# A change to a kernel

A Trainium2 kernel in raw Bass for eight cores. Each change is traced through the code before it is run; then its result is given, and at the end why.

## The inputs

From the reference program:

~~~python
kernel_name = 'mk_decoder_preln_d2_seqx_r8_a4bdd4'
~~~

The reference program's inputs, by name, type and shape, before any split over the cores:

~~~text
x: float32 [128, 64, 128]
ctx_1024: float32 [128, 64, 128]
mask_BxSxS2_ff0: float32 [128, 64, 64]
L0_attn_Wq: float32 [128, 128]
L0_attn_bq: float32 [128]
L0_attn_Wk: float32 [128, 128]
L0_attn_bk: float32 [128]
L0_attn_Wv: float32 [128, 128]
L0_attn_bv: float32 [128]
L0_attn_Wo: float32 [128, 128]
L0_attn_bo: float32 [128]
L0_attn_phase: float32 [16, 3]
L0_attn_threshold: float32 []
L0_attn_temperature: float32 []
L0_ffn_gate_w: float32 [8, 128]
L0_ffn_gate_b: float32 [8]
L0_ffn_w1: float32 [8, 256, 128]
L0_ffn_b1: float32 [8, 256]
L0_ffn_w3: float32 [8, 256, 128]
L0_ffn_b3: float32 [8, 256]
L0_ffn_w2: float32 [8, 128, 128]
L0_ffn_b2: float32 [8, 128]
L0_ffn_sw1: float32 [256, 128]
L0_ffn_sb1: float32 [256]
L0_ffn_sw3: float32 [256, 128]
L0_ffn_sb3: float32 [256]
L0_ffn_sw2: float32 [128, 128]
L0_ffn_sb2: float32 [128]
L1_attn_basis_w: float32 [64, 128]
L1_attn_core: float32 [64, 64]
L1_attn_head_residual: float32 [16, 64, 64]
L1_attn_v_w: float32 [128, 128]
L1_attn_v_b: float32 [128]
L1_attn_o_w: float32 [128, 128]
L1_attn_o_b: float32 [128]
L1_xattn_ln_g: float32 [128]
L1_xattn_ln_b: float32 [128]
L1_xattn_cln_g: float32 [128]
L1_xattn_cln_b: float32 [128]
L1_xattn_Wq: float32 [128, 1024]
L1_xattn_Wkv: float32 [128, 128]
L1_xattn_Wout: float32 [1024, 128]
L1_xattn_W1: float32 [128, 1024]
L1_xattn_W2: float32 [512, 128]
L1_ffn_w12: float32 [8, 512, 128]
L1_ffn_w3: float32 [8, 128, 256]
L1_ffn_gate_w: float32 [8, 128]
~~~

## The kernel

This version passes the check below. Parts that the changes do not touch are left out, as marked.

~~~python
import math
from contextlib import ExitStack, contextmanager
import concourse.bass as bass
from concourse import mybir
F32 = mybir.dt.float32
F32R = mybir.dt.float32r
ALU = mybir.AluOpType
ACT = mybir.ActivationFunctionType
AX = mybir.AxisListType
CORES = 8
WHOLE_BATCH, S, D = 128, 64, 128
B = WHOLE_BATCH // CORES
TOK = B * S
P = 128
TILE = 2 * S
NT = TOK // TILE
ST = 512
JT = ST // TILE
H = 16
HD = D // H
HK = H * S
# ... lines 22 to 25 left out
def apart(eng, sem):
    eng.sem_inc(sem, 1)
# ... lines 28 to 41 left out
        def sb(part, shape, dtype=F32):
            return ctx.enter_context(nc.sbuf_tensor(f"{name}_{part}", shape, dtype))
# ... lines 44 to 54 left out
    def then(instruction, before=False):
# ... lines 56 to 67 left out
def each(ticks, fn, later=0):
    return [(tick + later, 1, lambda _, k=k: fn(k)) for k, tick in enumerate(ticks)]
# ... lines 70 to 74 left out
def layer_norm(sb, sems, name, n, twice=False):
# ... lines 76 to 78 left out
    stats_done, moments_done, inverting, shift_done, power_set, apart_dve, apart_pool = sems(*(
# ... lines 80 to 131 left out
def first_layer(nc, io, kept, early):
    with phase(nc, "one") as (sb, ps, sem, sems, open_block):
        HP, W = H // 2, HD + 1
        E, EX, Y, R, RING, UP_RING = 8, 9, 10, 3, 5, 6
# ... lines 136 to 139 left out
        ident, wq, wk, wv, wo = (project_w[:, n * P:(n + 1) * P] for n in range(5))
        bq, bk, bv = (project_w[:, 5 * P + n:5 * P + n + 1] for n in range(3))
        head_mask = project_w[:, 5 * P + 3:5 * P + 3 + HP]
        x, q_all, vblock, scored, e, bias = kept.x, early.q_all, early.vblock, early.scored, early.e, early.bias
# ... lines 144 to 164 left out
        inv_t, bound, least, warm = (sb(n, [P, 1]) for n in ("inv_t", "bound", "least", "warm"))
        bv_wide, brow, bo = sb("bv_wide", [P, P]), sb("brow", [P, D]), project_w[:, 5 * P + 3 + HP:5 * P + 3 + HP + D]
        r_memory = sb("r_memory", [P, 2 * ST])
# ... lines 168 to 174 stand in the diff
        up_b, down_b = sb("up_b", [P, EX, 4]), sb("down_b", [P, D])
        not_first = sb("not_first", [P, JT * E])
        xnT, xnT_high, xnT_low = kept.xnT, kept.xnT_high, kept.xnT_low
        LR = S
        core, core_t = (kept.latent_w[:, n * LR:(n + 1) * LR] for n in range(2))
        heads = kept.latent_w[:, 2 * LR:].rearrange("r (h s) -> r h s", s=LR)
        basis_t = kept.weights[:, SECOND_W[0]:sum(SECOND_W[:2])]
# ... lines 182 to 184 left out
        cw = sb("cw", [P, NT, EX])
        bank = ps("bank", [P, 8, ST])
        S_BANK, PT_BANK, O_BANK, T_BANK, Q_BANK, K_BANK = 0, 2, 4, 5, 6, 7
        Y_BANK, R_BANK = Q_BANK, K_BANK
        H_BANK, EXPERT_BANK, FRONT_BANK, C_BANK = 0, 5, 7, O_BANK
        s_ps = bank[:, S_BANK:S_BANK + 2, :].rearrange("p b t -> p (b t)")
        pt_ps = bank[:, PT_BANK:PT_BANK + 2, :].rearrange("p b t -> p (b t)")
# ... lines 192 to 198 left out
        up_in = [sem(f"up_in{g}") for g in range(EX // R)]
        step, angles_done, sines, cleared = sems("step", "angles_done", "sines", "cleared")
        warm_set, warmed, bound_ready, factors_ready, mask_done, mask_parted_high, mask_parted_low, xn_dve = sems(
# ... lines 202 to 215 left out
        up_high_ready, up_low_ready, h_done, first_ready, product_ready, gate_clamped, linear_clamped, gated_ready, hidden_ready, expert_done, weighed_ready, added = sems(
# ... lines 217 to 222 left out
        apart_pool, apart_dve, same_set = sems("apart_pool", "apart_dve", "same_set")
# ... lines 224 to 227 left out
        scale = HD ** -0.5
        BODY, LATER, ADD_LATER = 10, 3, 4
        LOGITS = (BODY, BODY + 5)
        MIX = (BODY + 4, BODY + EX + 4)
        BY_DVE, BY_ACT, BY_POOL = (range(0, 4), range(0, 1)), (range(4, 5), range(1, 5)), (range(5, HP), range(5, HP))
        COMBINE, NEXT, ASK = 2, BODY + EX + ADD_LATER, BODY + 2 * EX
# ... lines 234 to 238 left out
        late = lambda tick, fn: ((tick, JT + 1, fn), (tick + JT + 2, NT - JT - 1, lambda k: fn(JT + 1 + k)))
# ... lines 240 to 243 left out
        def output_of(m):
            s, ei = divmod(m, EX)
# ... lines 246 to 255 left out
        def _(sp):
# ... lines 257 to 261 left out
            sp.dma_start(kept.latent_w[:, :], io["latent_w"][:, :]).then_inc(latent_in, 16)
# ... lines 263 to 268 left out
            for g in range(EX // R):
                if g >= UP_RING // R:
                    sp.wait_ge(up_low_ready, (g + 1) * R - UP_RING)
                at = g * R % UP_RING
                sp.dma_start(up[:, at:at + R, :, :], io["up0"][:, g * R:(g + 1) * R, :, :]).then_inc(up_in[g], 16)
# ... lines 274 to 277 left out
            sp.dma_start(kept.weights[:, :], io["second_w"][:, :]).then_inc(next_in, 16)
        @block.gpsimd
        def _(pool):
# ... lines 281 to 287 left out
                last = pool.memset(vblock[c * S:(c + 1) * S, :, :, c * W + HD:c * W + W], 1.0)
            last.then_inc(cleared, 1)
            pool.wait_ge(cleared, 2)
# ... lines 291 to 297 stand in the diff
                apart(pool, apart_pool)
                for h in BY_POOL[s]:
                    last = pool.tensor_scalar(kblock[:, h, half(s)], k_all[:, half(s)], head_mask[:, h:h + 1], 0.0, ALU.mult, ALU.add)
                last.then_inc(spread_pool, 1)
            def bias_rows(s):
                pool.wait_ge(brow_ready, 1)
                apart(pool, apart_pool)
                pool.wait_ge(xn_ready, s + 1)
                apart(pool, apart_pool)
                if s == 0:
                    pool.wait_ge(xn_dve, 1)
                    apart(pool, apart_pool)
                rows = x[:, s * JT:(s + 1) * JT, :]
                pool.tensor_tensor(rows, rows, brow[:, None, :].broadcast_to([P, JT, D]), ALU.add).then_inc(rows_biased, 1)
            def part_rows(i):
                pool.wait_ge(front_high, i + 1)
                apart(pool, apart_pool)
                pool.wait_ge(front_ready, i + 1)
# ... lines 316 to 322 stand in the diff
                    wait(pool, added, n)
                    rows = x[:, (n // Y) * JT:(n // Y + 1) * JT, :]
                    pool.tensor_tensor(rows, weighed[:, n % RING], rows, ALU.add).then_inc(added, 1)
            sums = kept.sums[:, :].rearrange("p (h s) -> p h s", s=LR)
            mean, by_half = kept.mean[:, :], lambda hf: heads[:, hf * HP:(hf + 1) * HP, :]
            COMBINED = (
# ... lines 329 to 332 left out
                (lambda: pool.tensor_tensor(core, core, core_t, ALU.add),
                 lambda: pool.tensor_scalar(core, core, 0.5, 0.0, ALU.mult, ALU.add),
                 lambda: pool.tensor_tensor(core, core, mean, ALU.subtract),
                 lambda: pool.tensor_scalar(core, core, 1.0 / H, 0.0, ALU.mult, ALU.add)),
                (lambda: pool.tensor_tensor(heads, heads, core[:, None, :].broadcast_to([P, H, LR]), ALU.add),))
            def combine(k):
                at = sum(len(steps) for steps in COMBINED[:k])
                if k == 0:
                    pool.wait_ge(latent_in, 16)
                for n, step_of in enumerate(COMBINED[k]):
                    if at + n:
                        pool.wait_ge(latent_step, at + n)
                    step_of().then_inc(latent_step, 1)
            spread_keys(0)
            at_ticks(pool, (6 + JT - 1, 1, lambda _: part_rows(JT - 1)), (5, NT, lambda i: expert_invert(pool, i)),
# ... lines 348 to 354 stand in the diff
            def mask_sums():
                pe.wait_ge(factors_ready, 1)
                for hf in range(2):
                    for c in range(2):
                        rows = slice(hf * S, hf * S + TERMS)
                        last = pe.matmul(s_ps[c * S:(c + 1) * S, hf * ST:(hf + 1) * ST], of_query[rows, :],
                                         factors[rows, :, :].rearrange("p h s -> p (h s)"), start=True, stop=True, tile_position=(hf * S, c * S))
                last.then_inc(mask_done, 1)
            def turn_rows(s):
# ... lines 364 to 367 left out
                for j in range(JT):
                    last = pe.transpose(bank[:, T_BANK, j * P:(j + 1) * P], xn0[:, s * JT + j, :], ident)
# ... lines 370 to 377 left out
            def project_values(s):
                for b in range(B // 2):
                    for c in range(2):
                        last = pe.matmul(bank[c * S:(c + 1) * S, PT_BANK + s, b * S:(b + 1) * S],
                                         xnT0[:, s, b * S:(b + 1) * S], by_pair(wv)[:, :, c, :], start=True, stop=True, tile_position=(0, c * S))
                last.then_inc(v_done, 1)
            def scores(i):
                if i % JT == 0:
                    s = i // JT
                    pe.wait_ge(q_ready, s + 1)
                    for spread in (spread_dve, spread_act, spread_pool):
# ... lines 389 to 396 stand in the diff
                    for hf in range(2):
                        rows = slice(hf * S, (hf + 1) * S)
                        last = pe.matmul(s_ps[b * S:(b + 1) * S, hf * ST:(hf + 1) * ST], q_all[rows, at],
                                         kblock[rows, :, at], start=True, stop=False, tile_position=(hf * S, b * S))
                if i == 0:
# ... lines 402 to 409 stand in the diff
                    pe.matmul(bank[:, into, :], kept.same[:, :], kept.same[:, None, :].broadcast_to([P, 4, P]), start=True, stop=True)
            def busy_after_scores(_):
                pe.wait_ge(shifted_ready, NT)
                stay_busy(S_BANK, 4)
            def turn_weights(i):
# ... lines 415 to 418 left out
                for g in range(HP):
                    last = pe.transpose(pt_ps[:, g * P:(g + 1) * P], e[:, i % 2, g * P:(g + 1) * P], ident)
# ... lines 421 to 443 left out
            def turn_outputs(i):
# ... lines 445 to 447 left out
                pe.transpose(bank[:, T_BANK, i % JT * P:(i % JT + 1) * P], ao[:, i, :], ident).then_inc(ao_done, 1)
# ... lines 449 to 454 left out
            def turn_front(i):
# ... lines 456 to 460 left out
                pe.transpose(bank[:, FRONT_BANK, i % JT * P:(i % JT + 1) * P], xn[:, i % 2, :], ident).then_inc(front_done, 1)
# ... lines 462 to 475 left out
            def hidden_products(m):
                s, ei = divmod(m, EX)
                if ei == 0:
                    pe.wait_ge(front_low, (s + 1) * JT)
                if s == 0:
                    pe.wait_ge(up_low_ready, ei + 1)
# ... lines 482 to 484 left out
                for b in range(4):
                    if b % 2 == 0:
                        wait(pe, first_ready, 2 * m + b // 2 - 1)
# ... lines 488 to 524 left out
            def ask(k):
                if k == 0:
                    pe.wait_ge(latent_step, LATENT_STEPS)
                    pe.wait_ge(next_keys, 1)
                    pe.wait_ge(first_ready, 4 * EX)
                    pe.wait_ge(product_ready, 4 * EX)
# ... lines 531 to 533 left out
                for hf in range(2):
                    n, at = 2 * k + hf, slice(hf * S, (hf + 1) * S)
                    for c in range(2):
                        last = pe.matmul(bank[c * S:(c + 1) * S, H_BANK + n % 4, :], heads[at, n + c * HP, :], kept.keys[at, half(0)],
                                         start=True, stop=True, tile_position=(hf * S, c * S))
                last.then_inc(ask_done, 1)
            mask_sums()
            pe.wait_ge(project_in, 16)
# ... lines 542 to 548 stand in the diff
                     (3, JT, turn_outputs), (1, NT, turn_weights), (3 + JT, JT, lambda k: turn_outputs(JT + k)),
                     (3, NT, project_outputs), (2, NT, weigh_values), *late(6, turn_front), (2, 2, turn_context),
                     *each(LOGITS[1:], lambda _: gate_logits(1)), *each(MIX, turn_mix),
                     (NEXT + 3, 1, turn_next), (NEXT + 4, 1, keys_next),
                     (BODY + LATER, 2 * EX - 1, outputs), (ASK + 1, 1, lambda _: outputs(2 * EX - 1)),
                     (ASK, 2, lambda k: [ask(2 * k + n) for n in range(2)]), (NT, BODY - NT, busy_after_scores))
            pe.wait_ge(c_ready, 2)
            stay_busy(C_BANK, 8)
        @block.vector
        def _(dve):
# ... lines 559 to 564 left out
            def reduce_angles():
# ... lines 566 to 569 left out
                then(dve.tensor_tensor(angles[:, :, :], phases, quarters[:, :, None].broadcast_to([P, 2, HH]), ALU.add))
                then(dve.tensor_scalar(turns[:, :, :], angles[:, :, :], 1 / (2 * math.pi), MAGIC, ALU.mult, ALU.add))
                then(dve.tensor_scalar(turns[:, :, :], turns[:, :, :], MAGIC, None, ALU.subtract))
# ... lines 573 to 577 left out
            def mask_factors():
                dve.wait_ge(sines, 1)
                then(dve.tensor_tensor(pair[:, :], angles[:, 0, :], angles[:, 1, :], ALU.mult))
                dve.tensor_tensor(factors, of_key[:, None, :].broadcast_to([P, HH, S]), pair[:, :, None].broadcast_to([P, HH, S]),
                                  ALU.mult).then_inc(factors_ready, 1)
            def temperature():
                then(dve.tensor_scalar(inv_t[:, :], tmp, 1e-6, None, ALU.add))
                then(dve.reciprocal(inv_t[:, :], inv_t[:, :]))
# ... lines 586 to 592 stand in the diff
                dve.tensor_scalar(k_all[:, half(s)], bank[:, K_BANK, :], bk, None, ALU.add).then_inc(k_ready, 1)
            def spread_keys(s):
                dve.wait_ge(k_ready, s + 1)
                for h in BY_DVE[s]:
                    last = dve.tensor_scalar(kblock[:, h, half(s)], k_all[:, half(s)], head_mask[:, h:h + 1], None, ALU.mult)
                last.then_inc(spread_dve, 1)
            def shift(i):
                dve.wait_ge(s_done, i + 1)
                dve.tensor_reduce(top[:, i % 2, :], by_head(s_ps), axis=AX.X, op=ALU.max).then_inc(topped, 1)
                dve.wait_ge(topped, i + 1)
                wait(dve, e_ready, i - 1)
                dve.tensor_tensor(by_head(scored[:, i % 2, :]), by_head(s_ps), top[:, i % 2, :, None].broadcast_to([P, H, S]), ALU.subtract)\
                    .then_inc(shifted_ready, 1)
            def normalise(i):
# ... lines 607 to 609 left out
                dve.tensor_tensor(ao[:, i, :].rearrange("p (h d) -> p h d", d=HD), o_ps[:, :, 0:HD],
                                  inv[:, i % 2, :, None].broadcast_to([P, H, HD]), ALU.mult).then_inc(out_ready, 1)
            def bias_row(_):
                dve.wait_ge(brow_done, 1)
                dve.tensor_tensor(brow[:, :], bank[:, O_BANK, 0:D], bo, ALU.add).then_inc(brow_ready, 1)
# ... lines 615 to 623 stand in the diff
                dve.tensor_tensor(row(i), bank[:, Y_BANK, i % JT * P:(i % JT + 1) * P], row(i), ALU.add).then_inc(x1_ready, 1)
                dve.wait_ge(x1_ready, i + 1)
                cross_measure(dve, row, i)
# ... lines 627 to 669 left out
            def products(m):
                ei = m % EX
                for hf in range(2):
                    dve.wait_ge(first_ready, 2 * m + hf + 1)
# ... lines 674 to 699 left out
            def queries_next(n):
                dve.wait_ge(ask_done, n // 2 + 1)
                dve.tensor_scalar(kept.qT[:, n * ST:(n + 1) * ST], bank[:, H_BANK + n % 4, :], LR ** -0.5, None, ALU.mult).then_inc(ask_dve, 1)
# ... lines 703 to 712 left out
            dve.tensor_scalar(bqs[:, :], bq, scale, None, ALU.mult).then_inc(bias_scaled, 1)
            dve.wait_ge(x_in[1], 16)
            norm_measure(dve, row, 1)
            dve.tensor_copy(bv_wide[:, :], bv.broadcast_to([P, P])).then_inc(wide_ready, 1)
            keys(0)
# ... lines 718 to 728 stand in the diff
        def _(act):
            row = lambda t: x[:, t, :]
            def normalise(s):
# ... lines 732 to 735 left out
            def normalise_front(i):
                wait(act, front_done, i - 1)
                expert_apply(act, lambda t: xn[:, t % 2, :], row, i, rows_ready)
            def evacuate_rows(s):
                act.wait_ge(t_done, s + 1)
                act.activation(xnT0[:, s, :], bank[:, T_BANK, :], ACT.Copy).then_inc(xnT_ready, 1)
# ... lines 742 to 744 left out
            def queries(s):
                act.wait_ge(bias_scaled, 1)
                act.wait_ge(q_done, s + 1)
                act.activation(q_all[:, half(s)], bank[:, Q_BANK, :], ACT.Identity, bias=bqs[:, 0:1], scale=scale).then_inc(q_ready, 1)
            def values(s):
                act.wait_ge(cleared, 2)
                act.wait_ge(v_done, s + 1)
                for c in range(2):
                    into, products = values_of(s, c)
                    last = act.activation(into, products, ACT.Copy)
                last.then_inc(values_ready, 1)
            def spread_keys(s):
                act.wait_ge(k_ready, s + 1)
                for h in BY_ACT[s]:
                    last = act.activation(kblock[:, h, half(s)], k_all[:, half(s)], ACT.Copy, scale=head_mask[:, h:h + 1])
                last.then_inc(spread_act, 1)
            def keys(s):
                act.wait_ge(k_done, s + 1)
                act.activation(k_all[:, half(s)], bank[:, K_BANK, :], ACT.Identity, bias=bk).then_inc(k_ready, 1)
            def mask_sigmoids():
                act.wait_ge(mask_done, 1)
                act.wait_ge(bound_ready, 1)
                act.activation(bias[:, :], s_ps, ACT.Sigmoid, bias=bound[:, 0:1], scale=inv_t[:, 0:1]).then_inc(sines, 1)
            def mask_logarithms():
                act.wait_ge(sines, 2)
# ... lines 770 to 776 stand in the diff
                act.activation(e[:, i % 2, :], scored[:, i % 2, :], ACT.Exp).then_inc(e_ready, 1)
            def evacuate_weights(i):
                act.wait_ge(pt_done, i + 1)
                wait(act, o_done, i - 1)
                act.activation(pt[:, i % 2, :], pt_ps, ACT.Copy).then_inc(pt_ready, 1)
            def square_context(s):
                act.wait_ge(ctx_in, 2 * 16)
                act.activation(r[:, s, :], r[:, s, :], ACT.Square).then_inc(squared, 1)
            def evacuate_context(s):
                act.wait_ge(r_done, s + 1)
                act.activation(rT[:, s * JT:(s + 1) * JT, :].rearrange("p t d -> p (t d)"), bank[:, R_BANK, :], ACT.Copy)\
                    .then_inc(rT_ready, 1)
            def evacuate_outputs(i):
                act.wait_ge(ao_done, i + 1)
                act.activation(aoT[:, tile(i)], bank[:, T_BANK, i % JT * P:(i % JT + 1) * P], ACT.Copy).then_inc(aoT_ready, 1)
            def front(i):
                act.wait_ge(front_done, i + 1)
                turned = bank[:, FRONT_BANK, i % JT * P:(i % JT + 1) * P]
                act.activation(xnT_high[:, tile(i)], turned, ACT.Copy).then_inc(front_high, 1)
                act.activation(xnT[:, tile(i)], turned, ACT.Copy).then_inc(front_ready, 1)
            def part_up(ei):
                act.wait_ge(up_in[ei // R], 16)
                act.activation(up_high[:, ei].rearrange("p b f -> p (b f)"), up[:, ei % UP_RING].rearrange("p b f -> p (b f)"), ACT.Copy)\
                    .then_inc(up_high_ready, 1)
            def route_exponentials(s):
                act.wait_ge(route, s * ROUTE + EXP_INPUT)
                act.activation(ex[:, :, :], shifted[:, :, :], ACT.Exp).then_inc(exped, 1)
            def evacuate_mix(s):
                act.wait_ge(c_done, s + 1)
                wait(act, expert_done, (s - 1) * Y + BIASED + 1)
                act.activation(cwT[0:EX, :], bank[0:EX, C_BANK, :], ACT.Copy, scale=ALPHA).then_inc(c_ready, 1)
            def body(m):
                ei = m % EX
                act.wait_ge(moe_in, 5 * 16)
                for hf in range(2):
                    act.wait_ge(h_done, 4 * m + 2 * hf + 1)
                    wait(act, product_ready, 2 * (m - R) + hf + 1)
                    act.activation(first[:, m % R, hf, :], bank[:, H_BANK + 2 * hf, :], ACT.Identity,
                                   bias=up_b[:, ei, 2 * hf:2 * hf + 1]).then_inc(first_ready, 1)
                if m:
                    gate(m - 1)
            def gate(m):
                act.wait_ge(gate_clamped, m + 1)
                wait(act, hidden_ready, m - R + 1)
                act.activation(gated[:, m % R, :], prod[:, m % R, 0, :], ACT.Silu, scale=ALPHA).then_inc(gated_ready, 1)
            def weigh(m):
                for n in outputs_with(m):
# ... lines 824 to 831 left out
                    else:
                        for j in range(JT):
                            last = act.activation(weighed[:, n % RING, j, :], product[:, j, :], ACT.Copy,
                                                  scale=cw[:, s * JT + j, y:y + 1])
# ... lines 836 to 838 left out
            def evacuate_next(_):
# ... lines 840 to 842 left out
                act.activation(xnT[:, half(0)], bank[:, NEXT_BANK, :], ACT.Copy).then_inc(next_rows, 1)
            def evacuate_keys(_):
                act.wait_ge(next_keys_done, 1)
                act.activation(kept.keys[:, half(0)], bank[:, NEXT_BANK, :], ACT.Copy).then_inc(next_keys, 1)
            def queries_next(n):
                act.wait_ge(ask_done, n // 2 + 1)
                act.activation(kept.qT[:, n * ST:(n + 1) * ST], bank[:, H_BANK + n % 4, :], ACT.Copy, scale=LR ** -0.5).then_inc(ask_act, 1)
# ... lines 850 to 859 left out
            queries(0)
            spread_keys(0)
            part_mask()
# ... lines 863 to 873 stand in the diff
    with phase(nc, "two") as (sb, ps, sem, sems, open_block):
        HP, W, KV, C, E = H // 2, HD + 1, 64, 4, 8
        RING, UP_RING, UP_GROUP = 3, 4, 2
        x, xn, xnT, xnT_high, xnT_low = kept.x, kept.xn, kept.xnT, kept.xnT_high, kept.xnT_low
        ident, basis_t, wv, wo, wkv, bo, bv, gain, offset, cgain, coffset = (
            kept.weights[:, sum(SECOND_W[:n]):sum(SECOND_W[:n + 1])] for n in range(len(SECOND_W)))
        bv_wide, brow, warm = sb("bv_wide", [P, P]), sb("brow", [P, D]), sb("warm", [P, 1])
        w_high, w_low, keys_all = kept.w_high, kept.w_low, kept.keys
        heads = kept.latent_w[:, 2 * S:].rearrange("r (h s) -> r h s", s=S)
        query_memory = kept.qT
        qT = carve(query_memory, 0, 2, HP, ST)
        first, hidden = carve(query_memory, 0, RING, 2, ST), carve(query_memory, RING * 2 * ST, RING, 2, ST)
        scored, e = (sb(n, [P, 2, HK]) for n in ("scored", "e"))
        top, total, inv = (sb(n, [P, 2, H]) for n in ("top", "total", "inv"))
        with ExitStack() as latent_only:
            early = lambda part, shape: latent_only.enter_context(nc.sbuf_tensor(f"two_{part}", shape, F32))
            vblock = early("vblock", [P, B, HP, 2 * W])
            causal, pt, wq = early("causal", [P, HK]), early("pt", [P, 2, HK]), early("wq", [P, HP, P])
        up_high, up_low = (sb(n, [P, E, 4, P], F32R) for n in ("up_high", "up_low"))
        ptx = sb("ptx", [P, 2, HP, TILE])
        ao_memory = sb("ao_memory", [P, 2 * TOK])
        ao, aoT, up = carve(ao_memory, 0, NT, D), carve(ao_memory, TOK, TOK), carve(ao_memory, 0, UP_RING, 4, P)
# ... lines 896 to 913 left out
        S_BANK, PT_BANK, O_BANK, T_BANK, CONTEXT_BANK, YX_BANK, FRONT_BANK = 0, 2, 4, 5, 6, 6, 7
        FEED_BANKS, DOWN_BANK, H_BANK, EXPERT_BANK, LOGIT_BANK = (2, 4, 2, 4, 0, 0, 0, 0), (4, 0), 0, 4, (5, 6)
        s_ps, pt_ps = two_banks(S_BANK), two_banks(PT_BANK)
# ... lines 917 to 944 left out
        rows_ready, last_done, last_high, last_ready, last_low, logits_done, route, exped, cw_ready, up_high_ready, \
            up_low_ready, h_done, first_ready, hidden_ready, expert_done, added = sems(
                "rows_ready", "last_done", "last_high", "last_ready", "last_low", "logits_done", "route", "exped", "cw_ready",
                "up_high_ready", "up_low_ready", "h_done", "first_ready", "hidden_ready", "expert_done", "added")
        apart_pool, apart_dve = sems("apart_pool", "apart_dve")
# ... lines 950 to 952 left out
        WIDE, BODY, LATER = 11, 22, 2
        ASK = (((2, range(0, 4)), (3, range(4, HP))), ((8, range(HP, HP + 2)), (9, range(HP + 2, HP + 4)), (10, range(HP + 4, 2 * HP))),
# ... lines 955 to 957 left out
        LOGITS = (BODY + 1, BODY + 5)
# ... lines 959 to 970 left out
        ASK_BANKS = (5, 6, 7, 5, 6, 7, 5, 6) + (0, 1, 0, 1, 2, 3, 0, 1) + (5, 6, 7, 5, 6, 7, 5, 6)
# ... lines 972 to 974 left out
        def query_of(n):
            s, k = (n // HP + 1) % 2, n % HP
            scale, product = KV ** -0.5, bank[:, ASK_BANKS[n], :]
# ... lines 978 to 1003 left out
        def _(sp):
# ... lines 1005 to 1012 left out
            for g in range(E // UP_GROUP):
                if g >= UP_RING // UP_GROUP:
                    sp.wait_ge(up_low_ready, (g + 1) * UP_GROUP - UP_RING)
                at = g * UP_GROUP % UP_RING
                sp.dma_start(up[:, at:at + UP_GROUP], io["up1"][:, g * UP_GROUP:(g + 1) * UP_GROUP, :, :]).then_inc(up_in[g], 16)
# ... lines 1018 to 1026 left out
        def _(pool):
# ... lines 1028 to 1040 left out
            def shift(i):
                pool.wait_ge(topped, i + 1)
                apart(pool, apart_pool)
                pool.tensor_tensor(by_head(scored[:, i % 2, :]), by_head(scored[:, i % 2, :]), wide(top[:, i % 2, :]),
                                   ALU.subtract).then_inc(shifted_ready, 1)
# ... lines 1046 to 1053 left out
            def part_front(i, high, ready, low):
# ... lines 1055 to 1058 left out
                pool.tensor_tensor(xnT_low[:, tile(i)], xnT[:, tile(i)], xnT_high[:, tile(i)].bitcast(F32), ALU.subtract).then_inc(low, 1)
            part_last = lambda i: part_front(i, last_high, last_ready, last_low)
            def shift_wide(i):
                pool.wait_ge(topx, i + 1)
                apart(pool, apart_pool)
                pool.tensor_tensor(by_head(scored[:, i % 2, :]), by_head(scored[:, i % 2, :]), wide(top[:, i % 2, :]),
                                   ALU.subtract).then_inc(shiftx_ready, 1)
# ... lines 1066 to 1076 left out
        def _(pe):
            def stay_busy(into, count):
                for _ in range(count):
                    pe.matmul(bank[:, into, :], kept.same[:, :], kept.same[:, None, :].broadcast_to([P, 4, P]), start=True, stop=True)
# ... lines 1081 to 1162 left out
            def turn_outputs(i):
# ... lines 1164 to 1167 left out
                pe.transpose(bank[:, T_BANK, of_half(i)], ao[:, i, :], ident).then_inc(ao_done, 1)
            def project_outputs(i):
                pe.wait_ge(aoT_ready, i + 1)
                pe.matmul(bank[:, T_BANK, of_half(i)], aoT[:, tile(i)], wo, start=True, stop=True).then_inc(y_done, 1)
# ... lines 1172 to 1192 left out
            def turn_again(i):
# ... lines 1194 to 1198 left out
                pe.transpose(bank[:, FRONT_BANK, of_half(i)], xn[:, i, :], ident).then_inc(front_done, 1)
# ... lines 1200 to 1262 left out
            def turn_last(i):
# ... lines 1264 to 1268 left out
                pe.transpose(bank[:, FRONT_BANK, of_half(i)], xn[:, i, :], ident).then_inc(last_done, 1)
# ... lines 1270 to 1276 left out
            def hidden_products(m):
                s, ei = divmod(m, E)
                if ei == 0:
                    pe.wait_ge(last_low, (s + 1) * JT)
                if s == 0:
                    pe.wait_ge(up_low_ready, ei + 1)
# ... lines 1283 to 1285 left out
                for b in range(4):
                    if b % 2 == 0:
                        wait(pe, first_ready, 2 * m + b // 2 - 1)
# ... lines 1289 to 1316 left out
        def _(dve):
            row = lambda t: x[:, t, :]
            def part_weights(_):
                dve.wait_ge(w_parted_high, 1)
                dve.tensor_tensor(w_low[:, :, :].rearrange("p g c -> p (g c)"), wq[:, :, :].rearrange("p g c -> p (g c)"),
                                  w_high[:, :, :].rearrange("p g c -> p (g c)").bitcast(F32), ALU.subtract).then_inc(w_parted_low, 1)
            def values(s):
                dve.wait_ge(v_done, s + 1)
                into, products = values_of(s, 0)
                dve.tensor_copy(into, products).then_inc(v_dve, 1)
            def queries(n):
                dve.wait_ge(q_done, n + 1)
                if n >= HP and n % HP < 2:
                    dve.wait_ge(s_done, n // HP * JT)
                into, products, scale, _ = query_of(n)
                dve.tensor_scalar(into, products, scale, None, ALU.mult).then_inc(q_dve, 1)
            def add_bias(i):
# ... lines 1334 to 1337 left out
                dve.tensor_tensor(scored[:, i % 2, :], s_ps, causal[:, :], ALU.add).then_inc(added_bias, 1)
                dve.wait_ge(added_bias, i + 1)
                dve.tensor_reduce(top[:, i % 2, :], by_head(scored[:, i % 2, :]), axis=AX.X, op=ALU.max).then_inc(topped, 1)
            def normalise(i):
# ... lines 1342 to 1344 left out
                dve.tensor_tensor(ao[:, i, :].rearrange("p (h d) -> p h d", d=HD), o_ps[:, :, 0:HD],
                                  inv[:, i % 2, :, None].broadcast_to([P, H, HD]), ALU.mult).then_inc(out_ready, 1)
# ... lines 1347 to 1349 left out
            def residual(i):
                dve.wait_ge(y_done, i + 1)
                dve.wait_ge(rows_biased, i // JT + 1)
                dve.tensor_tensor(row(i), bank[:, T_BANK, of_half(i)], row(i), ALU.add).then_inc(x4_ready, 1)
# ... lines 1354 to 1360 left out
            def part_w1(_):
                dve.wait_ge(w1_high_ready, 1)
                dve.tensor_tensor(w1_low[:, :], w1, w1_high[:, :].bitcast(F32), ALU.subtract).then_inc(w1_low_ready, 1)
# ... lines 1364 to 1407 left out
            def part_up(ei):
                if ei == 0:
                    early_used(dve)
                dve.wait_ge(up_high_ready, ei + 1)
                dve.tensor_tensor(up_low[:, ei], up[:, ei % UP_RING], up_high[:, ei].bitcast(F32), ALU.subtract).then_inc(up_low_ready, 1)
# ... lines 1413 to 1441 left out
            def products(m):
                for hf in range(2):
                    dve.wait_ge(first_ready, 2 * m + hf + 1)
# ... lines 1445 to 1448 left out
            def add(m):
                s, ei = divmod(m, E)
# ... lines 1451 to 1462 left out
            dve.tensor_copy(bv_wide[:, :], bv.broadcast_to([P, P])).then_inc(wide_ready, 1)
# ... lines 1464 to 1471 left out
        def _(act):
# ... lines 1473 to 1481 left out
            def evacuate_rows(_):
                act.wait_ge(t_done, 1)
                act.activation(xnT[:, half(1)], bank[:, T_BANK, :], ACT.Copy).then_inc(row_ready, 1)
# ... lines 1485 to 1488 left out
            def keys(_):
                act.wait_ge(k_done, 1)
                act.activation(keys_all[:, half(1)], bank[:, O_BANK, :], ACT.Copy).then_inc(k_ready, 1)
            def values(s):
                act.wait_ge(v_done, s + 1)
                into, products = values_of(s, 1)
                act.activation(into, products, ACT.Copy).then_inc(v_act, 1)
            def queries(n):
                act.wait_ge(q_done, n + 1)
                if n >= HP and n % HP < 2:
                    act.wait_ge(s_done, n // HP * JT)
                into, products, scale, _ = query_of(n)
                act.activation(into, products, ACT.Copy, scale=scale).then_inc(q_act, 1)
            def exponentials(i):
# ... lines 1503 to 1505 left out
            def evacuate_weights(i):
                act.wait_ge(pt_done, i + 1)
                wait(act, o_done, i - 1)
                act.activation(pt[:, i % 2, :], pt_ps, ACT.Copy).then_inc(pt_ready, 1)
            def evacuate_outputs(i):
                act.wait_ge(ao_done, i + 1)
                act.activation(aoT[:, tile(i)], bank[:, T_BANK, of_half(i)], ACT.Copy).then_inc(aoT_ready, 1)
            def evacuate_context(s):
                act.wait_ge(c_done, s + 1)
                act.activation(cnT[:, half(s)], bank[:, CONTEXT_BANK, :], ACT.Identity, bias=coffset, scale=cgain).then_inc(c_ready, 1)
            def context_keys(s):
                act.wait_ge(kx_done, s + 1)
                act.activation(context_k[:, half(s)], bank[:, CONTEXT_BANK, :], ACT.Copy).then_inc(kx_ready, 1)
# ... lines 1519 to 1522 left out
            def front(i):
# ... lines 1524 to 1528 left out
                act.activation(xnT_high[:, tile(i)], turned, ACT.Identity, bias=offset, scale=gain).then_inc(front_high, 1)
                act.activation(xnT[:, tile(i)], turned, ACT.Identity, bias=offset, scale=gain).then_inc(front_ready, 1)
            def last_front(i):
# ... lines 1532 to 1536 left out
                act.activation(xnT_high[:, tile(i)], turned, ACT.Copy).then_inc(last_high, 1)
                act.activation(xnT[:, tile(i)], turned, ACT.Copy).then_inc(last_ready, 1)
            def part_w1(_):
                act.wait_ge(feed_in, 2 * 16)
                act.activation(w1_high[:, :], w1, ACT.Copy).then_inc(w1_high_ready, 1)
            def tangents(n):
                act.wait_ge(feed_done, 2 * n + 1)
                wait(act, feed_ready, n - 1)
                act.activation(gated[:, n % 2, :], bank[:, FEED_BANKS[n], :], ACT.Tanh, scale=0.5).then_inc(tangents_ready, 1)
# ... lines 1546 to 1551 left out
            def evacuate_wide(i):
# ... lines 1553 to 1556 left out
                act.activation(ptx[:, i % 2], pt_ps.rearrange("p (g t) -> p g t", t=TILE), ACT.Copy).then_inc(ptx_ready, 1)
            def outputs_wide(i):
# ... lines 1559 to 1562 left out
                act.activation(oT.rearrange("p g b s -> p b g s"), bank[:, O_BANK:O_BANK + 2, :].rearrange("p b (g s) -> p b g s", s=S),
                               ACT.Copy).then_inc(oT_ready, 1)
            def part_up(ei):
                act.wait_ge(up_in[ei // UP_GROUP], 16)
                act.activation(up_high[:, ei].rearrange("p b f -> p (b f)"), up[:, ei % UP_RING].rearrange("p b f -> p (b f)"), ACT.Copy)\
                    .then_inc(up_high_ready, 1)
            def route_exponentials(s):
                act.wait_ge(route, s * ROUTE + EXP_INPUT)
                act.activation(ex[:, :, :], shifted[:, :, :], ACT.Tanh, scale=0.5).then_inc(exped, 1)
            def body(m):
                for hf in range(2):
# ... lines 1574 to 1577 left out
                    act.activation(first[:, m % RING, hf, :], bank[:, H_BANK + 2 * hf, :], ACT.Silu).then_inc(first_ready, 1)
# ... lines 1579 to 1592 left out
def build(nc, io):
    io["stored_out"] = [nc.alloc_semaphore(name=f"out_stored{u}") for u in range(2)]
    with ExitStack() as whole:
        def keep(part, shape, dtype=F32):
            return whole.enter_context(nc.sbuf_tensor(f"kept_{part}", shape, dtype))
        kept, early = Buffers(), Buffers()
        kept.x, kept.xnT = keep("x", [P, NT, D]), keep("xnT", [P, TOK])
        kept.xnT_high, kept.xnT_low = (keep(n, [P, TOK], F32R) for n in ("xnT_high", "xnT_low"))
        kept.latent_w, kept.mean, kept.sums = (keep(n, [P, w]) for n, w in (("latent_w", 2 * S + H * S), ("mean", S), ("sums", H * S // 2)))
        kept.same = keep("same", [P, P], F32R)
# ... lines 1603 to 1608 left out
        kept.qT, kept.xn, kept.keys = keep("qT", [P, 2 * H // 2 * ST]), keep("xn", [P, NT, D]), keep("keys", [P, TOK])
        kept.w_high, kept.w_low = (keep(n, [P, H // 2, P], F32R) for n in ("w_high", "w_low"))
        kept.weights = keep("weights", [P, sum(SECOND_W)])
        kept.mask, _ = keep("mask", [P, NT, S]), keep("rest_of_attention", [P, S])
# ... lines 1613 to 1629 left out
    which = np.full((S, 2), -1)
# ... lines 1631 to 1698 left out
        for core in range(CORES):
# ... lines 1700 to 1705 left out
~~~

## The check

Each version is built for the chip and then run in the instruction-level simulator with its race detector on. The run must end, and the outputs must be finite and agree with the reference within bounds. A version can fail by a data race, a semaphore race, a deadlock, NaN or inf, wrong values, a read of memory that it has not written, or a refusal by the build. The simulator fills memory that was never written with NaN and refuses most reads of bytes that still belong to an earlier tile.

## Change 1, to the kernel above

~~~diff
--- before.py
+++ after.py
@@ -168,7 +168,7 @@
         r = carve(r_memory, 0, 2, ST)
         crossed, xn, cwT = carve(r_memory, 0, 2, D), carve(r_memory, 2 * D, 2, D), carve(r_memory, ST, ST)
         decay, rT = sb("decay", [P, ST]), sb("rT", [P, NT, D])
-        mask_high, mask_low = (sb(n, [P, HK], F32R) for n in ("mask_high", "mask_low"))
+        mask_parts = sb("mask_parts", [P, HK], F32R)
         up = sb("up", [P, UP_RING, 4, P])
         up_high, up_low = (sb(n, [P, EX, 4, P], F32R) for n in ("up_high", "up_low"))
         gate, gate_b = sb("gate", [P, E]), sb("gate_b", [P, E])
@@ -291,7 +291,8 @@
             pool.memset(cw[:, :, 0:1], 1 / ALPHA).then_inc(cw_set, 1)
             norm_invert_first(pool)
             pool.wait_ge(project_in, 16)
-            pool.tensor_copy(kept.same[:, :], ident).then_inc(same_set, 1)
+            pool.tensor_tensor(kept.same[:, :].rearrange("p (c s) -> p c s", s=S), ident[:, None, 0:S].broadcast_to([P, 2, S]),
+                               ident[:, None, S:P].broadcast_to([P, 2, S]), ALU.add).then_inc(same_set, 1)
             norm_invert(pool, 1)
             def spread_keys(s):
                 pool.wait_ge(k_ready, s + 1)
@@ -316,7 +317,14 @@
                 apart(pool, apart_pool)
                 pool.tensor_tensor(xnT_low[:, tile(i)], xnT[:, tile(i)], xnT_high[:, tile(i)].bitcast(F32), ALU.subtract)\
                     .then_inc(front_low, 1)
+            def part_up(ei):
+                pool.wait_ge(up_high_ready, ei + 1)
+                apart(pool, apart_pool)
+                pool.tensor_tensor(up_low[:, ei], up[:, ei % UP_RING], up_high[:, ei].bitcast(F32), ALU.subtract).then_inc(up_low_ready, 1)
             def add(m):
+                if m + ADD_LATER < 2 * EX:
+                    pool.wait_ge(first_ready, 2 * (m + ADD_LATER) + 1)
+                    apart(pool, apart_pool)
                 for n in outputs_with(m):
                     pool.wait_ge(weighed_ready, n + 1)
                     apart(pool, apart_pool)
@@ -348,7 +356,7 @@
                      (2, 1, lambda _: spread_keys(1)),
                      (3, NT, lambda i: cross_invert(pool, i)), *late(6, lambda i: i == JT - 1 or part_rows(i)),
                      *each((2, 5), bias_rows), (BODY + ADD_LATER, 2 * EX - LAST, add), (NEXT, 2, lambda k: next_invert(pool, k)),
-                     (COMBINE, len(COMBINED), combine))
+                     (4, UP_RING, part_up), (BODY + 2, EX - UP_RING, lambda k: part_up(UP_RING + k)), (COMBINE, len(COMBINED), combine))
             pool.wait_ge(next_in, 16)
         @block.tensor
         def _(pe):
@@ -389,8 +397,6 @@
                         pe.wait_ge(spread, s + 1)
                 if i == 0:
                     pe.wait_ge(sines, 2)
-                if i == 0:
-                    pe.wait_ge(same_set, 1)
                 wait(pe, shifted_ready, i)
                 for b in range(2):
                     at = slice(i * TILE + b * S, i * TILE + (b + 1) * S)
@@ -402,8 +408,7 @@
                     pe.wait_ge(mask_parted_low, 1)
                 for hf in range(2):
                     columns = slice(hf * ST, (hf + 1) * ST)
-                    pe.matmul(s_ps[:, columns], kept.same[:, :], mask_high[:, columns], start=False, stop=False)
-                    last = pe.matmul(s_ps[:, columns], kept.same[:, :], mask_low[:, columns], start=False, stop=True)
+                    last = pe.matmul(s_ps[:, columns], kept.same[:, :], mask_parts[:, columns], start=False, stop=True)
                 last.then_inc(s_done, 1)
             def stay_busy(into, count):
                 for _ in range(count):
@@ -542,7 +547,10 @@
             turn_rows(0)
             project_keys(0)
             project_queries(0)
+            pe.wait_ge(same_set, 1)
+            stay_busy(T_BANK, 3)
             turn_rows(1)
+            stay_busy(PT_BANK, 4)
             at_ticks(pe, (0, NT, scores), (0, 1, lambda _: project_keys(1)), (0, 1, lambda _: [project_values(s) for s in range(2)]),
                      (1, 1, lambda _: project_queries(1)), (1, 1, bias_row), *each(LOGITS[:1], gate_logits),
                      (BODY, 2 * EX, hidden_products), (NT, BODY - NT, busy_after_scores),
@@ -586,7 +594,7 @@
                 dve.tensor_scalar(bound[:, :], thr, inv_t[:, 0:1], -1.0, ALU.mult, ALU.mult).then_inc(bound_ready, 1)
             def part_mask():
                 dve.wait_ge(mask_parted_high, 1)
-                dve.scalar_tensor_tensor(out=mask_low[:, :], in0=bias[:, :], scalar=0.3, in1=mask_high[:, :].bitcast(F32),
+                dve.scalar_tensor_tensor(out=mask_parts[S:P, :], in0=bias[S:P, :], scalar=0.3, in1=mask_parts[S:P, :].bitcast(F32),
                                          op0=ALU.mult, op1=ALU.subtract).then_inc(mask_parted_low, 1)
             def keys(s):
                 dve.wait_ge(k_done, s + 1)
@@ -615,9 +623,6 @@
             def run_context(s):
                 dve.wait_ge(squared, s + 1)
                 dve.tensor_tensor_scan(r[:, s, :], decay[:, :], r[:, s, :], 0.0, ALU.mult, ALU.add).then_inc(r_ready, 1)
-            def part_up(ei):
-                dve.wait_ge(up_high_ready, ei + 1)
-                dve.tensor_tensor(up_low[:, ei], up[:, ei % UP_RING], up_high[:, ei].bitcast(F32), ALU.subtract).then_inc(up_low_ready, 1)
             def residual(i):
                 dve.wait_ge(y_done, i + 1)
                 dve.wait_ge(rows_biased, i // JT + 1)
@@ -718,11 +723,10 @@
             spread_keys(0)
             part_mask()
             at_ticks(dve, (3, NT, normalise), *each(LOGITS[:1], route_scores), (BODY, 2 * EX, products), (5, NT, cross), (0, NT, shift),
-                     (BODY - 3, 3, lambda k: [part_up(UP_RING * k // 3 + n) for n in range(UP_RING // 3)]), (3, NT, residual),
+                     (3, NT, residual),
                      (2, 1, lambda _: spread_keys(1)), (1, 1, bias_row), (0, 2, run_context),
                      *each(LOGITS[1:], lambda _: route_scores(1)), *each(LOGITS[:1], route_pick), *each(LOGITS[:1], route_mix, 1),
                      *each(LOGITS[1:], lambda _: route_pick(1), 2), *each(LOGITS[1:], lambda _: route_mix(1), 3),
-                     (BODY + 3, EX - UP_RING, lambda k: part_up(UP_RING + k)),
                      (NEXT, 2, measure_next), (ASK, 1, lambda _: multiply(2 * EX - 1)), (ASK, 2, lambda k: [queries_next(HP // 2 * k + n) for n in (1, 3)]),
                      (ASK + 1, LAST, lambda k: add_last(2 * Y - LAST + k)))
         @block.scalar
@@ -770,7 +774,7 @@
                 act.activation(bias[:, :], bias[:, :], ACT.Ln, bias=least[:, 0:1]).then_inc(sines, 1)
             def part_mask():
                 act.wait_ge(sines, 3)
-                act.activation(mask_high[:, :], bias[:, :], ACT.Copy, scale=0.3).then_inc(mask_parted_high, 1)
+                act.activation(mask_parts[:, :], bias[:, :], ACT.Copy, scale=0.3).then_inc(mask_parted_high, 1)
             def exponentials(i):
                 act.wait_ge(shifted_ready, i + 1)
                 wait(act, pt_done, i - 1)
@@ -863,11 +867,11 @@
             evacuate_rows(1)
             act.activation(warm[:, :], least[:, :], ACT.Exp)
             at_ticks(act, *each(LOGITS[:1], route_exponentials), (BODY, 2 * EX, body), (ASK, 1, lambda _: gate(2 * EX - 1)),
-                     (0, 1, lambda _: keys(1)), (0, 2, values), (1, NT, exponentials), (1, 1, lambda _: queries(1)),
-                     (3, NT, evacuate_outputs),
-                     (2, 1, lambda _: spread_keys(1)), (0, 2, square_context), (2, 2, evacuate_context), *late(6, front),
+                     (0, 1, lambda _: keys(1)), (0, 1, lambda _: [values(s) for s in range(2)]),
+                     (0, 2, square_context), (3, NT, evacuate_outputs), (1, NT, evacuate_weights), (1, 1, lambda _: queries(1)),
+                     (0, NT, exponentials), (2, 1, lambda _: spread_keys(1)), (2, 2, evacuate_context), *late(6, front),
                      (3, UP_RING, part_up), (BODY + 1, EX - UP_RING, lambda k: part_up(UP_RING + k)), (4, NT, normalise_cross),
-                     *late(5, normalise_front), (1, NT, evacuate_weights), *each(LOGITS[1:], lambda _: route_exponentials(1), 1), *each(MIX, evacuate_mix),
+                     *late(5, normalise_front), *each(LOGITS[1:], lambda _: route_exponentials(1), 1), *each(MIX, evacuate_mix),
                      (BODY + LATER, 2 * EX - 1, weigh), (ASK + 1, 1, lambda _: weigh(2 * EX - 1)), (NEXT + 1, 2, normalise_next),
                      (NEXT + 3, 1, evacuate_next), (NEXT + 4, 1, evacuate_keys), (ASK, 2, lambda k: [queries_next(HP // 2 * k + n) for n in (0, 2)]))
 def second_layer(nc, io, kept):
~~~

### Trace

1. Hunks in order.
 - `mask_high`/`mask_low` become one `mask_parts` [128, 1024] F32R.
 - `kept.same` becomes a sum of two halves of `ident`, written by Pool; `same_set` is kept.
 - Pool gains `part_up` (`up`, `up_high`, `up_low`, `up_low_ready`), and `add` gains a wait on `first_ready`.
 - Pool ticks: `part_up` at 4..9 and 12..14.
 - PE `scores(0)` loses its `same_set` wait; the two mask matmuls become one.
 - PE prologue gains `wait_ge(same_set, 1)`, three busy matmuls in T_BANK (5) and four in PT_BANK (2).
 - DVE `part_mask` writes rows 64..127 of `mask_parts` in place; DVE loses `part_up` and its two tick entries.
 - ACT `part_mask` writes `mask_parts`; ACT ticks are reordered: both `values` at 0, `exponentials(i)` at tick i, `evacuate_weights` ahead of it.

2. New `kept.same`. Element [k, c*64+s] is `ident[k, s] + ident[k, 64+s]`, which is 1 exactly when k mod 64 = s. Both operands are [128, 2, 64] in SBUF, and Pool has waited for `project_in`. The mask matmul then gives out[m] = mask_parts[m mod 64] + mask_parts[64 + m mod 64]. Other printed readers of `kept.same` are `stay_busy` calls, whose results are overwritten.

3. Are those rows the two parts of the same mask value? ACT writes 0.3*bias, rounded, on all 128 rows. DVE waits for `mask_parted_high` and replaces rows 64..127 with 0.3*bias − high. So out[m] = high[m mod 64] + low[64 + m mod 64], which needs bias[r] = bias[r+64]. `mask_sums` writes rows `c*S:(c+1)*S` for c = 0 and 1 from the same `of_query[rows, :]` and `factors[rows]`, so the sums agree. The sigmoid adds per-partition `bound` and `inv_t`, built from `thr` and `tmp`; their definitions are left out, and the names suggest one scalar spread over partitions. The logarithm adds `least`, whose filling is also left out. Nothing printed makes the halves differ.

4. Legality of the DVE operation: `bias[S:P]`, `mask_parts[S:P]` and the output all start at partition 64. The two SBUF inputs therefore share a quadrant, and the Trainium skill's hang condition for inputs in different quadrants is not met. Output and in1 coincide element for element, with no shifted overlap, and a two-tensor operation has no 2-port mode by the skill's VectorE page. The output is F32R, as before.

5. Does the single mask matmul accumulate properly? The score matmuls use `start=True, stop=False` on each 64-row half, then the mask matmul adds with `start=False` over 128 rows. The b=1 start clears only its own quadrants of the bank. Both 512-column banks get exactly one mask product. PE's `mask_parted_low` wait covers DVE's rows and, through DVE's own wait, ACT's rows 0..63. This closes.

6. Busy matmuls in bank 5. `turn_rows(0)` wrote it and ACT `evacuate_rows(0)` reads it, then increments `xnT_ready`. Can the filler collide with that read? It follows `project_keys(0)` and `project_queries(0)`, which consume `xnT0` for half 0; their wait lines are left out, but they cannot read that half without ACT's evacuation. `turn_rows(1)` overwrites all four blocks afterwards, and matmuls complete in program order.
 Bank 2: `mask_sums` uses banks 0 and 1, and `project_values(0)` first uses bank 2 at tick 0, later on PE with `start=True`. No printed reader touches it earlier.

7. `same_set` wait. Pool reaches the increment after `norm_invert_first` and `project_in`, with no PE result required in the printed part. `turn_rows(0)` already needs the first normalisation. No cycle. The wait now stands ahead of every PE read of `kept.same`, so dropping it from `scores(0)` is covered.

8. `part_up` on Pool. UP_RING = 6, R = 3, EX = 9. ACT `part_up` is at ticks 3..8 for experts 0..5 and 11..13 for 6..8; Pool is at 4..9 and 12..14. Pool waits `up_high_ready, ei + 1`, which ACT raises after waiting for the DMA, so `up` is covered transitively. Everything is in SBUF, and the subtraction has the form of Pool's existing `xnT_low` one.
 SP group 2 waits `up_low_ready` >= 3, reached by Pool's expert 2 at tick 6; slots 0..2 are then free of both ACT and Pool reads. PE `hidden_products(0)` at tick 10 needs 1, and experts 6..8 at ticks 16..18 need 7..9, raised at ticks 12..14. Only Pool increments the semaphore, nine times. DVE's removed waits on `up_high_ready` go with the removed reads.

9. New wait in `add(m)`: tick 14+m, `first_ready` >= 2*(m+4)+1.
 - m = 0 needs 9, raised by the first half of `body(4)` at ACT tick 14. `body` stands ahead of `front(7)` and `weigh` in that tick. Pool has `part_rows(7)` ahead of `add`, and `part_up(8)` after it. Does `body(4)` need `part_up(8)`? It needs only `up_low_ready` 5. Closed.
 - m = 5 needs 19, `body(9)`: PE needs `front_low` 8, given at Pool tick 14. Closed.
 - m = 9 needs 27, `body(13)`, tick 23. It needs `product_ready` 21 from `products(10)`, tick 20; `next_invert(0)` comes after `add` but nothing in `body(13)` uses it.
 - m = 13 needs 35, below the total of 36; m = 14 skips the wait.
 ACT `weigh(m)` at tick 13+m precedes `body(m+4)`. Can it wait on `add(m)` through the five-slot `weighed` ring? Twenty outputs are spread over eighteen steps, so the reused slot is several outputs back and `add(m-1)` is already issued. The exact waits are left out, but the distance leaves room.

10. ACT tick 0: `keys(1)`, `values(0)`, `values(1)`, `square_context(0)`, `exponentials(0)`. PE tick 0: `scores(0)`, `project_keys(1)`, both `project_values`. DVE runs `shift(0)` before `run_context(0)`. `exponentials(0)` needs `shifted_ready` 1, which needs only `scores(0)`. No return edge.

11. ACT tick 1: `evacuate_weights(0)` waits `pt_done` 1. PE `turn_weights(0)` needs e[0], now done at ACT tick 0, and the PT banks emptied by `values`, also tick 0. PE's earlier items, `scores(1)`, `project_queries(1)` and `bias_row`, need nothing that ACT does after this wait. Then come `queries(1)` and `exponentials(1)`.
 Tick 3: `evacuate_outputs(0)` needs `turn_outputs(0)`, which needs DVE `normalise(0)`, first in DVE's list, from `weigh_values(0)` at tick 2 with `pt_ready` 1. `evacuate_weights(2)` then needs `turn_weights(2)`, fed by `exponentials(2)` at tick 2. `residual(0)` follows `shift(3)` on DVE.
 Tick 7: PE runs `turn_weights(6)` and then `turn_outputs(4)`, while ACT evacuates output 4 and then weights 6. The first needs e 6 and `pt_ready` 6, both from ACT tick 6. Closed.

12. Buffer reuse under the new order: `exponentials(i)` waits `pt_done` i−1 before rewriting e[i%2]; `shift(i)` waits `e_ready` i−1 before rewriting scored[i%2]; `evacuate_weights(i)` waits `o_done` i−1. The waits count work, not ticks, so the shift of one tick leaves them right. `spread_keys(1)` at tick 2 and `queries(1)` at tick 1 still precede the needs of `scores(4)`.

13. Weighing. SBUF use falls by 4 KiB per partition. The riskiest new access is the in-place low part in rows 64..127 read through the folded `kept.same`; it is closed by `mask_sums` filling both c halves identically and by `mask_parted_low`. The riskiest wait is the one in `add`, closed by `body` standing first in each ACT tick from 14 to 27. What remains uncertain lies in left-out waits and in the filling of `thr`, `tmp` and `least`. The forecast is a pass.

Verdict before the run: it passes the check (chance of passing: 86 in 100).

### Result

The version passed the check. It also gave the right result on a Trainium2 chip.

## Why change 1 passed

A near version failed with a data race:

~~~text
RaceCondition: Single-core race (core 0)
READ(kept_same) without proper synchronization with prior op WRITE(kept_same) which is Pool instruction #16, but this READ is only synchronized with Pool instructions through #15.
Prior Instruction I-102 :  PL TensorTensor wait:S[one_project_in]>=16 out=[dt.float32r@kept_same_set:[[128, 128], [1, 128]]] in=[dt.float32@one_project_w_set:[[781, 128], [0, 2], [1, 64]], dt.float32@one_project_w_set+64:[[781, 128], [0, 2], [1, 64]]] op=AluOpType.add  update:S[one_same_set]++1
[cut]
~~~

From that version to this one:

~~~diff
--- before.py
+++ after.py
@@ -398,6 +398,4 @@
                 if i == 0:
                     pe.wait_ge(sines, 2)
-                if i == 0:
-                    pe.wait_ge(same_set, 1)
                 wait(pe, shifted_ready, i)
                 for b in range(2):
@@ -550,4 +548,5 @@
             project_keys(0)
             project_queries(0)
+            pe.wait_ge(same_set, 1)
             stay_busy(T_BANK, 3)
             turn_rows(1)
~~~

The place most easily broken is the first PE read of `kept.same`. Change 1 has Pool build it with a `tensor_tensor` that ends in `.then_inc(same_set, 1)`, and it puts new readers in the PE prologue: `stay_busy(T_BANK, 3)` and `stay_busy(PT_BANK, 4)` both multiply by `kept.same[:, :]`. Only a semaphore orders Pool's write before a PE read. The line that does so is `pe.wait_ge(same_set, 1)`, placed directly before `stay_busy(T_BANK, 3)`. PE takes it in program order, so it also covers the mask products in `scores` and all later filler.

The near version kept the wait inside `scores(0)`, which runs from `at_ticks`, after the prologue fillers. Its message names the write as `PL TensorTensor` with `update:S[one_same_set]++1`, output `kept_same_set`, Pool instruction #16, while the read is synchronized only through #15. The reading instruction's own line is cut; likely it is the first matmul of `stay_busy(T_BANK, 3)`, the earliest printed PE read. The two hunks move the one wait ahead of it. The deciding rule, that a cross-engine read needs a semaphore wait that covers the producer's write, directly or through another engine's own wait, agrees with the message and with the Trainium skill's overview page, where engines synchronize only through semaphores.

The trace in hindsight. The forecast was right. Step 7 decided it: the wait "now stands ahead of every PE read of `kept.same`". Step 5's "clears only its own quadrants" holds by the skill's PSUM page.

Step 9's count "m = 13 needs 35, below the total of 36" holds: the need is 2*(13+4)+1 = 35, and `body` runs 2*EX = 18 times with two increments each, which gives 36.

Steps 3, 6 and 9 leaned on left-out lines: the filling of `thr`, `tmp` and `least`, the waits in `project_keys` and `project_queries`, and the `weighed` ring waits. The pass, and the right result on the chip, settle these doubts for the run made.

To carry over. When a change adds an earlier reader of a buffer that another engine writes, such as filler matmuls in a prologue, find the first read in the reader's program order and check that the wait on the writer's semaphore stands before it.
